# Finer-grained drain of the last graph: split attention input, projection and final store, and neighbour scores taken straight from the turned state

A Trainium2 kernel in raw Bass, reviewed for correctness before it was run.

## The reference

~~~python
import numpy as np
import jax
import jax.numpy as jnp
def _softmax(x, axis=-1):
    return jax.nn.softmax(x, axis=axis)
def _gelu(x):
    return jax.nn.gelu(x, approximate=True)
def _silu(x):
    return jax.nn.silu(x)
def _sigmoid(x):
    return jax.nn.sigmoid(x)
def _layernorm(x, axis=-1, eps=1e-05):
    m = jnp.mean(x, axis=axis, keepdims=True)
    v = jnp.var(x, axis=axis, keepdims=True)
    return (x - m) / jnp.sqrt(v + eps)
def _scatter_add(tgt, idx, src, axis=0):
    return tgt.at[idx].add(src)
def _segment_sum(src, seg, n):
    return jax.ops.segment_sum(src, seg, n)
kernel_name = 'mk_adj_preln_d2_adj_r2_6b0c4a'
def setup_inputs(seed: int=0):
    np.random.seed(seed)
    _w = jnp.asarray
    def _rec_inputs():
        import jax
        import jax.numpy as jnp
        _gk = jax.random.key(seed)
        x = -0.0002928 + 1 * jax.random.normal(jax.random.fold_in(_gk, 1), (16, 512, 128), jnp.float32)
        _a = jax.random.bernoulli(jax.random.fold_in(_gk, 2), 0.015625, (16, 512, 512))
        adj = _a.astype(jnp.int32)
        return (x, adj)
    x, adj = _rec_inputs()
    def _L0_gnn_setup():
        import jax, jax.numpy as jnp
        import numpy as np
        OUT = 128
        NUM_LAYERS = 3
        def _gru_cell(inp, h, w_ih, w_hh, b_ih, b_hh):
            gi = inp @ w_ih.T + b_ih
            gh = h @ w_hh.T + b_hh
            i_r, i_z, i_n = jnp.split(gi, 3, axis=-1)
            h_r, h_z, h_n = jnp.split(gh, 3, axis=-1)
            r = jax.nn.sigmoid(i_r + h_r)
            z = jax.nn.sigmoid(i_z + h_z)
            n = jnp.tanh(i_n + r * h_n)
            return (1.0 - z) * n + z * h
        key = jax.random.key(seed)
        ks = jax.random.split(key, 8)
        B, N, D = (32, 256, 128)
        x = jax.random.normal(ks[0], (B, N, D), dtype=jnp.float32)
        adj = jax.random.randint(ks[1], (B, N, N), 0, 2, dtype=jnp.int32)
        s = 1.0 / np.sqrt(OUT)
        weight = jax.random.uniform(ks[2], (NUM_LAYERS, OUT, OUT), jnp.float32, -s, s)
        w_ih = jax.random.uniform(ks[3], (3 * OUT, OUT), jnp.float32, -s, s)
        w_hh = jax.random.uniform(ks[4], (3 * OUT, OUT), jnp.float32, -s, s)
        b_ih = jax.random.uniform(ks[5], (3 * OUT,), jnp.float32, -s, s)
        b_hh = jax.random.uniform(ks[6], (3 * OUT,), jnp.float32, -s, s)
        return {'x': x, 'adj': adj, 'weight': weight, 'w_ih': w_ih, 'w_hh': w_hh, 'b_ih': b_ih, 'b_hh': b_hh}
    _L0_gnn_all = _L0_gnn_setup()
    _L0_gnn_in = {k: v for k, v in _L0_gnn_all.items() if k in ('weight', 'w_ih', 'w_hh', 'b_ih', 'b_hh')}
    del _L0_gnn_all
    def _L1_gnn_setup():
        import jax, jax.numpy as jnp
        import numpy as np
        B, S, DIN, DOUT = (8, 1024, 128, 128)
        ALPHA = 0.2
        NEG = -9000000000000000.0
        key = jax.random.key(seed)
        k1, k2, k3, k4 = jax.random.split(key, 4)
        x = jax.random.normal(k1, (B, S, DIN), dtype=jnp.float32)
        adj = jax.random.randint(k2, (B, S, S), 0, 2, dtype=jnp.int32)
        limW = float(np.sqrt(6.0 / (DIN + DOUT)))
        lima = float(np.sqrt(6.0 / (2 * DOUT + 1)))
        W = jax.random.uniform(k3, (DOUT, DIN), jnp.float32, -limW, limW)
        a = jax.random.uniform(k4, (1, 2 * DOUT), jnp.float32, -lima, lima)
        return {'x': x, 'adj': adj, 'W': W, 'a': a}
    _L1_gnn_all = _L1_gnn_setup()
    _L1_gnn_in = {k: v for k, v in _L1_gnn_all.items() if k in ('W', 'a')}
    del _L1_gnn_all
    return {'x': x, 'adj': adj, 'L0_gnn_weight': _L0_gnn_in['weight'], 'L0_gnn_w_ih': _L0_gnn_in['w_ih'], 'L0_gnn_w_hh': _L0_gnn_in['w_hh'], 'L0_gnn_b_ih': _L0_gnn_in['b_ih'], 'L0_gnn_b_hh': _L0_gnn_in['b_hh'], 'L1_gnn_W': _L1_gnn_in['W'], 'L1_gnn_a': _L1_gnn_in['a']}
def reference(x, adj, L0_gnn_weight, L0_gnn_w_ih, L0_gnn_w_hh, L0_gnn_b_ih, L0_gnn_b_hh, L1_gnn_W, L1_gnn_a):
    import jax
    import jax.numpy as jnp
    def _L0_gnn_ref(x, adj, weight, w_ih, w_hh, b_ih, b_hh):
        import jax, jax.numpy as jnp
        import numpy as np
        OUT = 128
        NUM_LAYERS = 3
        def _gru_cell(inp, h, w_ih, w_hh, b_ih, b_hh):
            gi = inp @ w_ih.T + b_ih
            gh = h @ w_hh.T + b_hh
            i_r, i_z, i_n = jnp.split(gi, 3, axis=-1)
            h_r, h_z, h_n = jnp.split(gh, 3, axis=-1)
            r = jax.nn.sigmoid(i_r + h_r)
            z = jax.nn.sigmoid(i_z + h_z)
            n = jnp.tanh(i_n + r * h_n)
            return (1.0 - z) * n + z * h
        A = (adj != 0).astype(x.dtype)
        h = x
        L = weight.shape[0]
        for i in range(L):
            m = jnp.einsum('bnd,de->bne', h, weight[i])
            aggr = jnp.einsum('bst,bsd->btd', A, m)
            h = _gru_cell(aggr, h, w_ih, w_hh, b_ih, b_hh)
        return h
    def _L1_gnn_ref(x, adj, W, a):
        import jax, jax.numpy as jnp
        import numpy as np
        B, S, DIN, DOUT = (8, 1024, 128, 128)
        ALPHA = 0.2
        NEG = -9000000000000000.0
        h = jnp.einsum('bsf,of->bso', x, W)
        a1 = a[0, :DOUT]
        a2 = a[0, DOUT:]
        f_i = h @ a1
        f_j = h @ a2
        e = f_i[:, :, None] + f_j[:, None, :]
        e = jnp.where(e >= 0, e, ALPHA * e)
        att = jnp.where(adj > 0, e, NEG)
        att = jax.nn.softmax(att, axis=2)
        h_prime = jnp.einsum('bij,bjo->bio', att, h)
        return h_prime
    h = jnp.maximum(_layernorm(x, axis=-1), 0.0)
    x = x + _L0_gnn_ref(h, adj, L0_gnn_weight, L0_gnn_w_ih, L0_gnn_w_hh, L0_gnn_b_ih, L0_gnn_b_hh)
    h = jnp.maximum(_layernorm(x, axis=-1), 0.0)
    x = x + _L1_gnn_ref(h, adj, L1_gnn_W, L1_gnn_a)
    return x
_drawn_inputs = setup_inputs
def setup_inputs(seed=0):
    import zlib
    import numpy as np
    out = dict(_drawn_inputs(seed))
    spreads = {}
    factors = {}
    for name, (base, spread) in spreads.items():
        noise = np.random.default_rng([zlib.crc32(name.encode()), seed]).standard_normal(out[name].shape)
        drawn = base * np.exp(spread * noise) if base else spread * noise
        out[name] = jnp.asarray(drawn.astype(out[name].dtype))
    for name, factor in factors.items():
        out[name] = (out[name] * factor).astype(out[name].dtype)
    return out
~~~

## The kernel before

This version passed the check below.

Parts that the change does not touch are left out, as marked.

~~~python
from contextlib import ExitStack
import concourse.bass as bass
from concourse import mybir
F32 = mybir.dt.float32
F32R = mybir.dt.float32r
BF16 = mybir.dt.bfloat16
I32 = mybir.dt.int32
ALU = mybir.AluOpType
ACT = mybir.ActivationFunctionType
P = 128
RING = 4
EPS = 1e-5
SLOPE = 0.2
NEG = -2.0 ** 53
def graph_block(nc, x, adj, inner, outer, out):
    B, _, C, D = x.shape
    N = C * P
    LAYERS = 3
    assert D == P and LAYERS == 3 and C == 4
    GA, GB = LAYERS, LAYERS + 1
    ITERATIONS = B + GB
    def on(i, place):
        return not isinstance(i, int) or 0 <= i - place < B
    def through(i, s):
        if isinstance(i, int):
            return sum(on(j, t) for j in range(i + 1) for t in (2, 1, 0) if j < i or t >= s)
        return i * 3 - s
    def before(i, s):
        return through(i, s) - on(i, s) if isinstance(i, int) else i * 3 - s - 1
    def steps_before(i, s):
        return not isinstance(i, int) or before(i, s) > 0
    def last_step(i):
        return isinstance(i, int) and i == ITERATIONS - 3
    def gru_done(i):
        return isinstance(i, int) and i == ITERATIONS - 2
    with ExitStack() as ctx:
        def sb(name, shape, dt=F32):
            return ctx.enter_context(nc.sbuf_tensor(name, shape, dt))
        def bank(name):
            return ctx.enter_context(nc.psum_tensor(name, [P, 512], F32))
        def sem(name):
            return ctx.enter_context(nc.semaphore(name))
        ident = sb("ident", [P, P])
        halves = sb("halves", [P, C])
        inner_in = sb("inner_in", [P, (LAYERS + 3) * D])
        outer_in = sb("outer_in", [P, 3 * D + (D + 2) + D + 8])
        wihT, wlT = inner_in[:, 0:3 * D], inner_in[:, 3 * D:]
        whhT, wT = outer_in[:, 0:3 * D], outer_in[:, 3 * D:4 * D + 2]
        w_in, vecs = outer_in[:, 4 * D + 2:5 * D + 2], outer_in[:, 5 * D + 2:]
        whh_hi = sb("whh_hi", [P, 3 * D], F32R)
        whh_lo = sb("whh_lo", [P, 3 * D], F32R)
        wi_hi = sb("wi_hi", [P, LAYERS, 3 * D], F32R)
        wi_lo = sb("wi_lo", [P, LAYERS, 3 * D], F32R)
        bsum = sb("bsum", [P, 3])
        bias = sb("bias", [P, 3])
        adj_raw = sb("adj_raw", [P, 2, C, N], I32)
        x_ring = sb("x_ring", [P, RING, C, D])
# ... lines 58 to 87 left out
        h2n = sb("h2n", [P, C, D])
        h2T = sb("h2T", [P, N])
        hp = sb("hp", [P, RING, C, D + 2])
        g = sb("g", [P, 2, C, N])
        gmax = sb("gmax", [P, 2, C])
# ... lines 93 to 101 left out
        probT = sb("probT", [P, C, C, P])
        out_sb = [sb("out_sb", [P, C, D]), inner_in[:, 0:C * D].rearrange("p (c d) -> p c d", c=C)]
        X, R, Z, HN, IN = (bank(n) for n in ("X", "R", "Z", "HN", "IN"))
        G0, G1, G2 = (bank(n) for n in ("G0", "G1", "G2"))
        inner_loaded, outer_loaded = sem("inner_loaded"), sem("outer_loaded")
        stored = [sem(f"stored{j}") for j in range(2)]
        x_loaded = [sem(f"x_loaded{j}") for j in range(2)]
        adj_loaded = [sem(f"adj_loaded{j}") for j in range(2)]
# ... lines 110 to 130 left out
        g_turned, x2_done, st2_done, mv2_done = (sem(n) for n in ("g_turned", "x2_done", "st2_done", "mv2_done"))
        eps2_done, rstd2_done, x2c_done, h2n_done = (sem(n) for n in ("eps2_done", "rstd2_done", "x2c_done", "h2n_done"))
        h2_turned, h2T_done, fj_mm, hp_mm = (sem(n) for n in ("h2_turned", "h2T_done", "fj_mm", "hp_mm"))
        hp_done, g_done, top_done, ltop_done, nb_done = (sem(n) for n in ("hp_done", "g_done", "top_done", "ltop_done", "nb_done"))
        exp_done, prob_done, prob_turned, probT_done = (sem(n) for n in ("exp_done", "prob_done", "prob_turned", "probT_done"))
        att_mm, rsum_done, out_done = sem("att_mm"), sem("rsum_done"), sem("out_done")
        last_probT_done = sem("last_probT_done")
        block = ctx.enter_context(nc.Block())
        @block.sync
        def _(sp):
            def load_weights():
                sp.dma_start(outer_in[:], outer).then_inc(outer_loaded, 16)
                sp.dma_start(inner_in[:], inner).then_inc(inner_loaded, 16)
            def load_x(i, k):
                if i >= RING:
                    sp.wait_ge(x2_done, i - GA)
                if i >= 2:
                    sp.wait_ge(x_loaded[i % 2], i // 2 * 16)
                sp.dma_start(x_ring[:, k], x[i]).then_inc(x_loaded[i % 2], 16)
            def load_adjacency(i, k):
                if i >= 2:
                    sp.wait_ge(A_done, i - 1)
                    sp.wait_ge(neg_done, i - 1)
                    sp.wait_ge(adj_loaded[i % 2], i // 2 * 16)
                sp.dma_start(adj_raw[:, k % 2], adj[i]).then_inc(adj_loaded[i % 2], 16)
            def store(j):
                sp.wait_ge(out_done, (j + 1) * C)
                sp.dma_start(out[j], out_sb[j % 2][:]).then_inc(stored[j % 2], 16)
            load_x(0, 0)
            load_adjacency(0, 0)
            load_weights()
            for i in range(1, ITERATIONS + 1):
                if on(i, 0):
                    load_x(i, i % RING)
                    load_adjacency(i, i % RING)
                if on(i, GB + 1):
                    store(i - (GB + 1))
            for j in range(2):
                sp.wait_ge(stored[j], B // 2 * 16)
        @block.gpsimd
        def _(pool):
            pool.memset(ident[:], 0.0).then_inc(ident_zero, 1)
            pool.memset(halves[:], -0.5)
            pool.wait_ge(ident_zero, 1)
            pool.affine_select(out=ident[:], in_=ident[:], compare_op=ALU.not_equal, fill=1.0, base=0,
                               pattern=[[-1, P]], channel_multiplier=1).then_inc(consts, 1)
            def norm_scale(i, k):
                if on(i, 0):
                    pool.wait_ge(mv1_done, (i + 1) * C)
                    if i > 0:
                        pool.wait_ge(h0_done, i * C)
                    pool.tensor_scalar(ve1[:], mv1[:, :, 1], EPS, 0.25, ALU.add, ALU.mult).then_inc(eps1_done, 1)
                    pool.wait_ge(eps1_done, i + 1)
                    pool.tensor_tensor(rstd1[:], ve1[:], halves[:], ALU.pow).then_inc(rstd1_done, 1)
                    pool.wait_ge(rstd1_done, i + 1)
                    pool.tensor_tensor(mr1[:], mv1[:, :, 0], rstd1[:], ALU.mult).then_inc(mr1_done, 1)
                    pool.wait_ge(mr1_done, i + 1)
                    pool.tensor_scalar(off1[:], mr1[:], -1.0, None, ALU.mult).then_inc(off1_done, 1)
            def natural_low0(i, k):
                if on(i, 0):
# ... lines 191 to 199 left out
            def centre2(i, k):
                if on(i, GA) and not last_step(i) and not gru_done(i):
                    pool.wait_ge(mv2_done, (i - (GA - 1)) * C)
                    pool.tensor_tensor(x2c[:], x2[:, i % 3], mv2[:, :, 0:1].broadcast_to([P, C, D]),
                                       ALU.subtract).then_inc(x2c_done, 1)
            def scale2(i, k):
                if on(i, GA):
                    pool.wait_ge(mv2_done, (i - (GA - 1)) * C)
                    pool.tensor_scalar(ve2[:], mv2[:, :, 1], EPS, None, ALU.add).then_inc(eps2_done, 1)
                    pool.wait_ge(eps2_done, i - (GA - 1))
                    pool.tensor_tensor(rstd2[:], ve2[:], halves[:], ALU.pow).then_inc(rstd2_done, 1)
            def normed2(i, k):
                if on(i, GA) and not last_step(i) and not gru_done(i):
                    pool.wait_ge(x2c_done, i - (GA - 1))
                    pool.wait_ge(rstd2_done, i - (GA - 1))
                    pool.tensor_tensor(h2n[:], x2c[:], rstd2[:].rearrange("p (c o) -> p c o", o=1).broadcast_to([P, C, D]),
                                       ALU.mult).then_inc(h2n_done, 1)
            def full(i):
                centre2(i - 1, (i - 1) % RING)
# ... lines 219 to 254 left out
        def _(act):
            def wi_high(l):
                act.wait_ge(wi_made[l], 1)
                act.activation(wi_hi[:, l], (G0, G1, G2)[l][:, 0:3 * D], ACT.Identity, scale=0.5).then_inc(wi_hi_done[l], 1)
            def normed(i, k):
                if on(i, 0):
                    act.wait_ge(off1_done, i + 1)
                    for c in range(C):
                        act.activation(h0[:, c], x_ring[:, k, c], ACT.Relu, bias=off1[:, c:c + 1],
                                       scale=rstd1[:, c:c + 1]).then_inc(h0_done, 1)
            def natural_high0(i, k):
# ... lines 266 to 288 left out
            def own_candidate(i, k, s):
                if on(i, s):
                    act.wait_ge(hn_mm, through(i, s))
                    if steps_before(i, s):
                        act.wait_ge(rv_done, before(i, s))
                    if not steps_before(i, s):
                        act.wait_ge(bias_done, 1)
                    act.activation(hnb[:], HN[:], ACT.Identity, bias=bias[:, 2:3]).then_inc(hnb_done, 1)
            def reset_gate(i, k, s):
                if on(i, s):
                    act.wait_ge(r_mm, through(i, s))
                    if steps_before(i, s):
                        act.wait_ge(rv_done, before(i, s))
                    if not steps_before(i, s):
                        act.wait_ge(bias_done, 1)
                    act.activation(tr[:], R[:], ACT.Tanh, bias=bias[:, 0:1], scale=0.5).then_inc(tr_done, 1)
            def update_gate(i, k, s):
                if on(i, s):
                    act.wait_ge(z_mm, through(i, s))
                    if steps_before(i, s):
                        act.wait_ge(fresh_done, before(i, s))
                    if not steps_before(i, s):
                        act.wait_ge(bias_done, 1)
                    act.activation(tz[:], Z[:], ACT.Tanh, bias=bias[:, 1:2], scale=0.5).then_inc(tz_done, 1)
            def candidate(i, k, s):
                if on(i, s):
                    act.wait_ge(npre_done, through(i, s))
                    if steps_before(i, s):
                        act.wait_ge(h_done, before(i, s))
                    act.activation(gn[:], npre[:], ACT.Tanh, bias=vecs[:, 2:3]).then_inc(gn_done, 1)
            def attention_input(i, k):
                if on(i, GA):
                    act.wait_ge(h2_turned, i - (GA - 1))
                    act.activation(h2T[:], (Z if gru_done(i) else G0)[:], ACT.Relu).then_inc(h2T_done, 1)
            def values(i, k):
                if on(i, GA):
                    act.wait_ge(hp_mm, i - (GA - 1))
                    three_own, last_own = (X, IN) if gru_done(i) else (X, HN) if last_step(i) else (G1, G2)
                    act.copy(hp[:, k, 0:C - 1], three_own[:, 0:(C - 1) * (D + 2)])
                    act.copy(hp[:, k, C - 1], last_own[:, 0:D + 2]).then_inc(hp_done, 1)
            def exps(i, k, c):
                if on(i, GB):
                    if c == 0:
                        act.wait_ge(nb_done, (i - (GB - 1)) * 2)
                    if c == 2 and gru_done(i - 1):
                        act.wait_ge(nb_done, (i - (GB - 2)) * 2)
                    if c >= 2:
                        act.wait_ge(prob_done, (i - GB) * C + (c - 1))
                    act.activation(e1[:, c % 2], g[:, k % 2, c], ACT.Exp, bias=nb1[:, k % 2, c:c + 1])
                    act.activation(e2[:, c % 2], g[:, k % 2, c], ACT.Exp, bias=nb2[:, k % 2, c:c + 1], scale=SLOPE).then_inc(exp_done, 1)
            def turned_prob(i, k, c):
                if on(i, GB) and not gru_done(i - 1):
                    act.wait_ge(prob_turned, (i - GB) * C + (c + 1))
                    act.copy(probT[:, c], G1[:]).then_inc(probT_done, 1)
            def full(i):
# ... lines 344 to 373 left out
                state_high(i, i % RING, 2)
                attention_input(i, i % RING)
            normed(0, 0)
            first_state(0, 0)
# ... lines 378 to 471 left out
            state_high(4, 0, 2)
            attention_input(4, 0)
            for i in range(5, 16):
                full(i)
# ... lines 476 to 496 left out
            turned_prob(16, 0, 3)
            attention_input(16, 0)
            update_gate(16, 0, 1)
            candidate(16, 0, 1)
            values(16, 0)
            state_high(16, 0, 2)
            natural_high(16, 0, 2)
            exps(17, 1, 0)
            exps(17, 1, 1)
            neighbours_high(17, 1, 2)
            exps(17, 1, 2)
            own_candidate(17, 1, 2)
            reset_gate(17, 1, 2)
            attention_input(17, 1)
            update_gate(17, 1, 2)
            candidate(17, 1, 2)
            values(17, 1)
            turned_prob(17, 1, 0)
            exps(17, 1, 3)
            turned_prob(17, 1, 1)
            turned_prob(17, 1, 2)
            exps(18, 2, 0)
            turned_prob(17, 1, 3)
            exps(18, 2, 1)
            turned_prob(18, 2, 0)
            attention_input(18, 2)
            exps(18, 2, 2)
            values(18, 2)
            turned_prob(18, 2, 1)
            exps(18, 2, 3)
            turned_prob(18, 2, 2)
            exps(19, 3, 0)
            turned_prob(18, 2, 3)
            exps(19, 3, 1)
            exps(19, 3, 2)
            exps(19, 3, 3)
        @block.vector
        def _(dve):
            def whh_high():
                dve.wait_ge(outer_loaded, 16)
                dve.tensor_scalar(whh_hi[:, 0:2 * D], whhT[:, 0:2 * D], 0.5, None, ALU.mult)
                dve.tensor_scalar(whh_hi[:, 2 * D:], whhT[:, 2 * D:], 0.25, None, ALU.mult).then_inc(whh_hi_done, 1)
            def whh_low():
                dve.wait_ge(whh_hi_done, 1)
                dve.scalar_tensor_tensor(out=whh_lo[:, 0:2 * D], in0=whhT[:, 0:2 * D], scalar=0.5,
                                         in1=whh_hi[:, 0:2 * D].bitcast(F32), op0=ALU.mult, op1=ALU.subtract)
                dve.scalar_tensor_tensor(out=whh_lo[:, 2 * D:], in0=whhT[:, 2 * D:], scalar=0.25,
# ... lines 544 to 550 left out
            def wi_low(l):
                dve.wait_ge(wi_hi_done[l], 1)
                dve.scalar_tensor_tensor(out=wi_lo[:, l], in0=(G0, G1, G2)[l][:, 0:3 * D], scalar=0.5, in1=wi_hi[:, l].bitcast(F32),
                                         op0=ALU.mult, op1=ALU.subtract).then_inc(wi_lo_done[l], 1)
            def attention_vectors():
                dve.wait_ge(wa_made, 1)
                dve.tensor_copy(wT[:, D:D + 2], Z[:, 0:2]).then_inc(wa_done, 1)
            def x_stats(i, k):
                if on(i, 0):
# ... lines 560 to 635 left out
            def new_state(i, k, s):
                if on(i, s):
                    dve.wait_ge(fresh_done, through(i, s))
                    dve.wait_ge(kept_done, through(i, s))
                    if s == LAYERS - 1 and on(i, GA):
                        dve.wait_ge(g_turned, i - (GA - 1))
                    dve.scalar_tensor_tensor(out=hT[s + 1][:], in0=kept[:], scalar=0.5, in1=fresh[:], op0=ALU.mult,
                                             op1=ALU.subtract).then_inc(h_done, 1)
            def residual(i, k):
                if on(i, GA):
                    dve.wait_ge(g_turned, i - (GA - 1))
                    own = R if gru_done(i) else G0
                    dve.scalar_tensor_tensor(out=x2[:, i % 3], in0=own[:].rearrange("p (c d) -> p c d", c=C), scalar=0.5,
                                             in1=x_ring[:, (k + 1) % RING], op0=ALU.mult, op1=ALU.add).then_inc(x2_done, 1)
            def x2_stats(i, k):
                if on(i, GA):
                    dve.wait_ge(x2_done, i - (GA - 1))
                    for c in range(C):
                        dve.bn_stats(st2[:, c], x2[:, i % 3, c]).then_inc(st2_done, 1)
            def x2_mean(i, k):
                if on(i, GA):
                    dve.wait_ge(st2_done, (i - (GA - 1)) * C)
                    for c in range(C):
                        dve.bn_aggr(mv2[:, c], st2[:, c]).then_inc(mv2_done, 1)
            def normed2(i, k):
                if last_step(i) or gru_done(i):
                    dve.wait_ge(mv2_done, (i - (GA - 1)) * C)
                    dve.wait_ge(rstd2_done, i - (GA - 1))
                    for c in range(C):
                        nd = dve.tensor_scalar(h2n[:, c], x2[:, i % 3, c], mv2[:, c, 0:1], rstd2[:, c:c + 1], ALU.subtract, ALU.mult)
                    nd.then_inc(h2n_done, 1)
            def scores(i, k, lo=0, hi=C):
                if on(i, GB):
                    dve.wait_ge(fj_mm, i - (GB - 1))
                    for c in range(lo, hi):
                        dve.tensor_tensor_reduce(out=g[:, k % 2, c], in0=(HN if gru_done(i - 1) else G0)[:], in1=neg_ring[:, k, c], scale=1.0,
                                                 scalar=-3.0e38, op0=ALU.add, op1=ALU.max,
                                                 accum_out=gmax[:, k % 2, c:c + 1]).then_inc(g_done, 1)
            def offsets(i, k, lo=0, hi=C):
                if on(i, GB):
                    n = i - (GB - 1) + (lo > 0)
                    fi = hp[:, (k + 3) % RING, lo:hi, D]
                    dve.wait_ge(g_done, (i - GB) * C + hi)
                    dve.wait_ge(hp_done, i - (GB - 1))
                    dve.tensor_tensor(top[:, lo:hi], fi, gmax[:, k % 2, lo:hi], ALU.add).then_inc(top_done, 1)
                    dve.wait_ge(top_done, n)
                    dve.scalar_tensor_tensor(out=ltop[:, lo:hi], in0=top[:, lo:hi], scalar=SLOPE, in1=top[:, lo:hi], op0=ALU.mult,
                                             op1=ALU.max).then_inc(ltop_done, 1)
                    dve.wait_ge(ltop_done, n)
                    dve.tensor_tensor(nb1[:, k % 2, lo:hi], fi, ltop[:, lo:hi], ALU.subtract).then_inc(nb_done, 1)
                    dve.scalar_tensor_tensor(out=nb2[:, k % 2, lo:hi], in0=fi, scalar=SLOPE, in1=ltop[:, lo:hi], op0=ALU.mult,
                                             op1=ALU.subtract).then_inc(nb_done, 1)
            def probabilities(i, k, c):
# ... lines 689 to 692 left out
            def turned_prob(i, k, c):
                if gru_done(i - 1):
                    dve.wait_ge(prob_turned, (i - GB) * C + (c + 1))
                    dve.tensor_copy(probT[:, c], (R, Z)[c % 2][:]).then_inc(last_probT_done, 1)
            def output(i, k):
                if on(i, GB):
# ... lines 699 to 702 left out
                    if on(i - 2, GB):
                        dve.wait_ge(stored[i % 2], (i - GB) // 2 * 16)
                    for c in range(C):
                        dve.scalar_tensor_tensor(out=out_sb[i % 2][:, c], in0=(IN if gru_done(i - 1) else G2)[:, c * D:(c + 1) * D], scalar=rsum[:, k % 2, c:c + 1],
                                                 in1=x2[:, (i - 1) % 3, c], op0=ALU.mult, op1=ALU.add).then_inc(out_done, 1)
            def full(i):
                state_low(i - 1, (i - 1) % RING, 2)
# ... lines 710 to 987 left out
        def _(pe):
# ... lines 989 to 996 left out
            def make_wi(l):
                pe.wait_ge(inner_loaded, 16)
                pe.matmul((G0, G1, G2)[l][:, 0:3 * D], wlT[:, l * D:(l + 1) * D], wihT, start=True, stop=True).then_inc(wi_made[l], 1)
            def make_wa():
                pe.wait_ge(outer_loaded, 16)
                pe.matmul(Z[:, 0:2], w_in, vecs[:, 6:8], start=True, stop=True).then_inc(wa_made, 1)
            def three(acc, w_hi, w_lo, v_hi, v_lo, start, stop):
                pe.matmul(acc[:], w_lo, v_hi, start=start, stop=False)
                pe.matmul(acc[:], w_hi, v_lo, start=False, stop=False)
                return pe.matmul(acc[:], w_hi, v_hi, start=False, stop=stop)
            def neighbours(i, k, s):
                if on(i, s):
                    if s == 0:
# ... lines 1010 to 1012 left out
                        pe.wait_ge(hi_done[0], i + 1)
                    else:
                        pe.wait_ge(nat_lo_done[s], i - (s - 1))
                    for c in range(C):
                        for part in (nat_hi, nat_lo):
                            mm = pe.matmul(X[:], part[s][:, c], A_ring[:, (k - s) % RING, c],
                                           start=(c == 0 and part is nat_hi), stop=(c == C - 1 and part is nat_lo))
                    mm.then_inc(agg_mm, 1)
            def from_state(i, k, s, acc):
                if on(i, s):
                    j, used = (2, hnb_done) if acc is HN else (0, tr_done) if acc is R else (1, tz_done)
                    pe.wait_ge(lo_done[s], i - (s - 1 if s else -1))
                    pe.wait_ge(hi_done[s], i - (s - 1 if s else -1))
                    if not steps_before(i, s):
                        pe.wait_ge(whh_lo_done, 1)
                        if acc is Z:
# ... lines 1029 to 1031 left out
                    cols = slice(j * D, (j + 1) * D)
                    mm = three(acc, whh_hi[:, cols], whh_lo[:, cols], hT_hi[s][:], hT_lo[s][:], True, acc is HN)
                    if acc is HN:
                        mm.then_inc(hn_mm, 1)
            def from_neighbours(i, k, s, acc):
                if on(i, s):
                    j, done = (0, r_mm) if acc is R else (1, z_mm) if acc is Z else (2, in_mm)
                    pe.wait_ge(agg_lo_done, through(i, s))
                    if not on(i, s + 1):
                        pe.wait_ge(wi_lo_done[s], 1)
                    if acc is IN and steps_before(i, s):
                        pe.wait_ge(npre_done, before(i, s))
                    cols = slice(j * D, (j + 1) * D)
                    three(acc, wi_hi[:, s, cols], wi_lo[:, s, cols], agg_hi[:], agg_lo[:], acc is IN, True).then_inc(done, 1)
            def turn_input(i, k):
                if on(i, 0):
                    pe.wait_ge(h0_done, (i + 1) * C)
                    if through(i, 1) if isinstance(i, int) else True:
                        pe.wait_ge(agg_lo_done, through(i, 1))
                    for c in range(C):
                        mm = pe.transpose(X[:, c * P:(c + 1) * P], h0[:, c], ident[:])
                    mm.then_inc(turned[0], 1)
            def turn_state(i, k, s):
                if on(i, 1):
                    pe.wait_ge(h_done, through(i - 1, 0) if s == 1 else through(i, 1))
                    pe.wait_ge(agg_lo_done, through(i, 2) if s == 1 else through(i, 0))
                    for c in range(C):
                        mm = pe.transpose(X[:, c * P:(c + 1) * P], hT[s][:, c * P:(c + 1) * P], ident[:])
                    mm.then_inc(turned[s], 1)
            def turn_result(i, k):
                if on(i, GA):
                    pe.wait_ge(h_done, through(i - 1, 2))
                    if on(i, GB) and not gru_done(i):
                        pe.wait_ge(g_done, (i - (GB - 1)) * C)
                    own = R if gru_done(i) else G0
                    for c in range(C):
                        mm = pe.transpose(own[:, c * D:(c + 1) * D], hT[LAYERS][:, c * P:(c + 1) * P], ident[:])
                    mm.then_inc(g_turned, 1)
            def turn_normed(i, k):
                if on(i, GA):
                    pe.wait_ge(h2n_done, i - (GA - 1))
                    own = Z if gru_done(i) else G0
                    for c in range(C):
                        mm = pe.transpose(own[:, c * P:(c + 1) * P], h2n[:, c], ident[:])
                    mm.then_inc(h2_turned, 1)
            def project(i, k):
                if on(i, GA):
                    if last_step(i):
                        pe.wait_ge(agg_lo_done, through(i, 2))
                        pe.wait_ge(hnb_done, through(i, 2))
                    elif on(i, GB) and not gru_done(i):
                        pe.wait_ge(out_done, (i - (GB - 1)) * C)
                        pe.wait_ge(probT_done, (i - (GB - 1)) * C)
                    pe.wait_ge(h2T_done, i - (GA - 1))
                    three_own, last_own = (X, IN) if gru_done(i) else (X, HN) if last_step(i) else (G1, G2)
                    for c in range(C):
                        own = three_own[:, c * (D + 2):(c + 1) * (D + 2)] if c < C - 1 else last_own[:, 0:D + 2]
                        mm = pe.matmul(own, h2T[:, c * P:(c + 1) * P], wT, start=True, stop=True)
                    mm.then_inc(hp_mm, 1)
            def neighbour_terms(i, k):
                if on(i, GB):
                    pe.wait_ge(hp_done, i - (GB - 1))
                    for c in range(C):
                        mm = pe.transpose((HN if gru_done(i - 1) else G0)[:, c * P:(c + 1) * P], hp[:, (k + 3) % RING, c, D + 1:D + 2].broadcast_to([P, P]), ident[:])
                    mm.then_inc(fj_mm, 1)
            def turn_prob(i, k, c):
                if on(i, GB):
                    pe.wait_ge(prob_done, (i - GB) * C + (c + 1))
                    if c == 0:
                        pe.wait_ge(hp_done, i - (GB - 1))
                        if last_step(i - 1):
                            pe.wait_ge(probT_done, (i - GB) * C)
                    elif not gru_done(i - 1):
                        pe.wait_ge(probT_done, (i - GB) * C + c)
                    elif c >= 2:
                        pe.wait_ge(last_probT_done, c - 1)
                    own = G1 if not gru_done(i - 1) else R if c % 2 == 0 else Z
                    for j in range(C):
                        mm = pe.transpose(own[:, j * P:(j + 1) * P], prob[:, c, j * P:(j + 1) * P], ident[:])
                    mm.then_inc(prob_turned, 1)
            def attend(i, k, c):
                if on(i, GB):
                    if gru_done(i - 1):
                        pe.wait_ge(last_probT_done, c + 1)
                    else:
                        pe.wait_ge(probT_done, (i - GB) * C + (c + 1))
                    pe.wait_ge(hp_done, i - (GB - 1))
                    if last_step(i - 1):
                        pe.wait_ge(out_done, (i - GB) * C)
                    own = IN if gru_done(i - 1) else G2
                    for j in range(C):
                        mm = pe.matmul(own[:, c * D:(c + 1) * D], probT[:, c, j], hp[:, (k + 3) % RING, j, 0:D],
                                       start=(j == 0), stop=(j == C - 1))
                    mm.then_inc(att_mm, 1)
            def full(i):
                from_state(i - 1, (i - 1) % RING, 0, Z)
                from_neighbours(i - 1, (i - 1) % RING, 0, Z)
                project(i - 1, (i - 1) % RING)
                neighbours(i, i % RING, 2)
                from_state(i, i % RING, 2, R)
                from_state(i, i % RING, 2, Z)
                neighbour_terms(i, i % RING)
                from_state(i, i % RING, 2, HN)
                from_neighbours(i, i % RING, 2, R)
                from_neighbours(i, i % RING, 2, Z)
# ... lines 1137 to 1140 left out
                neighbours(i, i % RING, 1)
                from_state(i, i % RING, 1, HN)
                from_state(i, i % RING, 1, Z)
                turn_prob(i, i % RING, 0)
# ... lines 1145 to 1151 left out
                turn_prob(i, i % RING, 2)
                from_state(i, i % RING, 0, HN)
                neighbours(i, i % RING, 0)
                attend(i, i % RING, 2)
                turn_prob(i, i % RING, 3)
                from_state(i, i % RING, 0, R)
                turn_normed(i, i % RING)
                from_neighbours(i, i % RING, 0, R)
                attend(i, i % RING, 3)
# ... lines 1161 to 1271 left out
            from_state(4, 0, 0, R)
            turn_normed(4, 0)
            from_neighbours(4, 0, 0, R)
            attend(4, 0, 3)
# ... lines 1276 to 1280 left out
            from_neighbours(15, 3, 0, Z)
            project(15, 3)
            neighbours(16, 0, 2)
            neighbour_terms(16, 0)
            from_state(16, 0, 2, R)
            from_state(16, 0, 2, HN)
            from_state(16, 0, 2, Z)
            from_neighbours(16, 0, 2, R)
# ... lines 1289 to 1292 left out
            neighbours(16, 0, 1)
            from_state(16, 0, 1, HN)
            turn_prob(16, 0, 0)
            from_state(16, 0, 1, R)
# ... lines 1297 to 1303 left out
            attend(16, 0, 2)
            turn_normed(16, 0)
            attend(16, 0, 3)
            from_neighbours(16, 0, 1, IN)
            from_neighbours(16, 0, 1, Z)
            project(16, 0)
            neighbour_terms(17, 1)
            turn_state(16, 0, 2)
            idle(17, 2, 5)
            from_state(17, 1, 2, Z)
            turn_result(17, 1)
            from_state(17, 1, 2, R)
            neighbours(17, 1, 2)
            turn_prob(17, 1, 0)
            from_state(17, 1, 2, HN)
            from_neighbours(17, 1, 2, R)
            from_neighbours(17, 1, 2, IN)
            turn_normed(17, 1)
            from_neighbours(17, 1, 2, Z)
            project(17, 1)
            neighbour_terms(18, 2)
            attend(17, 1, 0)
            turn_result(18, 2)
            turn_prob(17, 1, 1)
            attend(17, 1, 1)
            turn_prob(17, 1, 2)
            attend(17, 1, 2)
            turn_prob(17, 1, 3)
            turn_prob(18, 2, 0)
            turn_normed(18, 2)
            attend(17, 1, 3)
            project(18, 2)
            turn_prob(18, 2, 1)
            neighbour_terms(19, 3)
            turn_prob(18, 2, 2)
            attend(18, 2, 0)
            attend(18, 2, 1)
            turn_prob(18, 2, 3)
            attend(18, 2, 2)
            attend(18, 2, 3)
            turn_prob(19, 3, 0)
            turn_prob(19, 3, 1)
            attend(19, 3, 0)
            turn_prob(19, 3, 2)
            attend(19, 3, 1)
            turn_prob(19, 3, 3)
            attend(19, 3, 2)
            attend(19, 3, 3)
INPUTS = ["x", "adj", "L0_gnn_weight", "L0_gnn_w_ih", "L0_gnn_w_hh", "L0_gnn_b_ih", "L0_gnn_b_hh", "L1_gnn_W", "L1_gnn_a"]
def kernel(**inputs):
    import numpy as np
    import concourse.bacc as bacc
    from concourse.bass_utils import run_bass_kernel_spmd
    x, adj, weight, w_ih, w_hh, b_ih, b_hh, W, a = (np.asarray(inputs[name]) for name in INPUTS)
    B, N, D = x.shape
    C = N // P
    def by_partition(v):
        return np.ascontiguousarray(v.reshape(B, C, P, -1).transpose(0, 2, 1, 3))
    inner = np.concatenate([w_ih.T] + [w.T for w in weight], axis=1)
    vectors = np.concatenate([b_ih, b_hh, a[0]]).reshape(8, D).T
# ... lines 1364 to 1366 left out
    for name, v in (("x", by_partition(x)), ("adj", by_partition(adj)), ("inner", inner), ("outer", outer)):
        v = np.ascontiguousarray(v)
        arrays[f"in_{name}"] = v
        args.append(nc.dram_tensor(f"in_{name}", v.shape, mybir.dt.from_np(v.dtype), kind="ExternalInput").ap())
    args.append(nc.dram_tensor("out_x", (B, P, C, D), F32, kind="ExternalOutput").ap())
    graph_block(nc, *args)
    result = run_bass_kernel_spmd(nc, [arrays], core_ids=[0]).results[0]["out_x"]
    return np.ascontiguousarray(result.reshape(B, P, C, D).transpose(0, 2, 1, 3).reshape(B, N, D))
~~~

## The change

The change shortens the tail of the pipeline, where the last graph has no other work to hide behind. For iteration 18 the normalised state is turned, passed through Relu and projected in two halves, so that PE's transposes and ACT's Relu start on chunks 0 and 1 while chunks 2 and 3 are still being made. For the last two graphs the broadcast neighbour term comes from one matmul of a broadcast weight column with `h2T`, so it no longer waits for the projected values to be copied out. The last result is stored chunk by chunk as each chunk is finished.

~~~diff
--- before.py
+++ after.py
@@ -32,8 +32,10 @@
     def last_step(i):
         return isinstance(i, int) and i == ITERATIONS - 3
     def gru_done(i):
         return isinstance(i, int) and i == ITERATIONS - 2
+    def h2T_parts(i, hi=C):
+        return i - GA + (1 if not gru_done(i) else 1 if hi < C else 2)
     with ExitStack() as ctx:
         def sb(name, shape, dt=F32):
             return ctx.enter_context(nc.sbuf_tensor(name, shape, dt))
         def bank(name):
@@ -153,10 +155,15 @@
                     sp.wait_ge(neg_done, i - 1)
                     sp.wait_ge(adj_loaded[i % 2], i // 2 * 16)
                 sp.dma_start(adj_raw[:, k % 2], adj[i]).then_inc(adj_loaded[i % 2], 16)
             def store(j):
-                sp.wait_ge(out_done, (j + 1) * C)
-                sp.dma_start(out[j], out_sb[j % 2][:]).then_inc(stored[j % 2], 16)
+                if j < B - 1:
+                    sp.wait_ge(out_done, (j + 1) * C)
+                    sp.dma_start(out[j], out_sb[j % 2][:]).then_inc(stored[j % 2], 16)
+                else:
+                    for c in range(C):
+                        sp.wait_ge(out_done, j * C + c + 1)
+                        sp.dma_start(out[j][:, c], out_sb[j % 2][:, c]).then_inc(stored[j % 2], 16)
             load_x(0, 0)
             load_adjacency(0, 0)
             load_weights()
             for i in range(1, ITERATIONS + 1):
@@ -165,9 +172,9 @@
                     load_adjacency(i, i % RING)
                 if on(i, GB + 1):
                     store(i - (GB + 1))
             for j in range(2):
-                sp.wait_ge(stored[j], B // 2 * 16)
+                sp.wait_ge(stored[j], (B // 2 + j * (C - 1)) * 16)
         @block.gpsimd
         def _(pool):
             pool.memset(ident[:], 0.0).then_inc(ident_zero, 1)
             pool.memset(halves[:], -0.5)
@@ -315,12 +322,12 @@
                     act.wait_ge(npre_done, through(i, s))
                     if steps_before(i, s):
                         act.wait_ge(h_done, before(i, s))
                     act.activation(gn[:], npre[:], ACT.Tanh, bias=vecs[:, 2:3]).then_inc(gn_done, 1)
-            def attention_input(i, k):
+            def attention_input(i, k, lo=0, hi=C):
                 if on(i, GA):
-                    act.wait_ge(h2_turned, i - (GA - 1))
-                    act.activation(h2T[:], (Z if gru_done(i) else G0)[:], ACT.Relu).then_inc(h2T_done, 1)
+                    act.wait_ge(h2_turned, h2T_parts(i, hi))
+                    act.activation(h2T[:, lo * P:hi * P], (Z if gru_done(i) else G0)[:, lo * P:hi * P], ACT.Relu).then_inc(h2T_done, 1)
             def values(i, k):
                 if on(i, GA):
                     act.wait_ge(hp_mm, i - (GA - 1))
                     three_own, last_own = (X, IN) if gru_done(i) else (X, HN) if last_step(i) else (G1, G2)
@@ -518,9 +525,10 @@
             exps(18, 2, 0)
             turned_prob(17, 1, 3)
             exps(18, 2, 1)
             turned_prob(18, 2, 0)
-            attention_input(18, 2)
+            attention_input(18, 2, 0, 2)
+            attention_input(18, 2, 2, 4)
             exps(18, 2, 2)
             values(18, 2)
             turned_prob(18, 2, 1)
             exps(18, 2, 3)
@@ -662,9 +670,10 @@
                     dve.wait_ge(mv2_done, (i - (GA - 1)) * C)
                     dve.wait_ge(rstd2_done, i - (GA - 1))
                     for c in range(C):
                         nd = dve.tensor_scalar(h2n[:, c], x2[:, i % 3, c], mv2[:, c, 0:1], rstd2[:, c:c + 1], ALU.subtract, ALU.mult)
-                    nd.then_inc(h2n_done, 1)
+                        if c == C - 1 or (gru_done(i) and c == C // 2 - 1):
+                            nd.then_inc(h2n_done, 1)
             def scores(i, k, lo=0, hi=C):
                 if on(i, GB):
                     dve.wait_ge(fj_mm, i - (GB - 1))
                     for c in range(lo, hi):
@@ -1066,34 +1075,39 @@
                     own = R if gru_done(i) else G0
                     for c in range(C):
                         mm = pe.transpose(own[:, c * D:(c + 1) * D], hT[LAYERS][:, c * P:(c + 1) * P], ident[:])
                     mm.then_inc(g_turned, 1)
-            def turn_normed(i, k):
+            def turn_normed(i, k, lo=0, hi=C):
                 if on(i, GA):
-                    pe.wait_ge(h2n_done, i - (GA - 1))
+                    pe.wait_ge(h2n_done, h2T_parts(i, hi))
                     own = Z if gru_done(i) else G0
-                    for c in range(C):
+                    for c in range(lo, hi):
                         mm = pe.transpose(own[:, c * P:(c + 1) * P], h2n[:, c], ident[:])
                     mm.then_inc(h2_turned, 1)
-            def project(i, k):
+            def project(i, k, lo=0, hi=C):
                 if on(i, GA):
                     if last_step(i):
                         pe.wait_ge(agg_lo_done, through(i, 2))
                         pe.wait_ge(hnb_done, through(i, 2))
                     elif on(i, GB) and not gru_done(i):
                         pe.wait_ge(out_done, (i - (GB - 1)) * C)
                         pe.wait_ge(probT_done, (i - (GB - 1)) * C)
-                    pe.wait_ge(h2T_done, i - (GA - 1))
+                    pe.wait_ge(h2T_done, h2T_parts(i, hi))
                     three_own, last_own = (X, IN) if gru_done(i) else (X, HN) if last_step(i) else (G1, G2)
-                    for c in range(C):
+                    for c in range(lo, hi):
                         own = three_own[:, c * (D + 2):(c + 1) * (D + 2)] if c < C - 1 else last_own[:, 0:D + 2]
                         mm = pe.matmul(own, h2T[:, c * P:(c + 1) * P], wT, start=True, stop=True)
-                    mm.then_inc(hp_mm, 1)
+                    if hi == C:
+                        mm.then_inc(hp_mm, 1)
             def neighbour_terms(i, k):
-                if on(i, GB):
+                if last_step(i - 1) or gru_done(i - 1):
+                    pe.wait_ge(h2T_done, h2T_parts(i - 1))
+                    pe.matmul((HN if gru_done(i - 1) else G0)[:], wT[:, D + 1:D + 2].broadcast_to([P, P]), h2T[:],
+                              start=True, stop=True).then_inc(fj_mm, 1)
+                elif on(i, GB):
                     pe.wait_ge(hp_done, i - (GB - 1))
                     for c in range(C):
-                        mm = pe.transpose((HN if gru_done(i - 1) else G0)[:, c * P:(c + 1) * P], hp[:, (k + 3) % RING, c, D + 1:D + 2].broadcast_to([P, P]), ident[:])
+                        mm = pe.transpose(G0[:, c * P:(c + 1) * P], hp[:, (k + 3) % RING, c, D + 1:D + 2].broadcast_to([P, P]), ident[:])
                     mm.then_inc(fj_mm, 1)
             def turn_prob(i, k, c):
                 if on(i, GB):
                     pe.wait_ge(prob_done, (i - GB) * C + (c + 1))
@@ -1329,13 +1343,15 @@
             turn_prob(17, 1, 2)
             attend(17, 1, 2)
             turn_prob(17, 1, 3)
             turn_prob(18, 2, 0)
-            turn_normed(18, 2)
+            turn_normed(18, 2, 0, 2)
+            turn_normed(18, 2, 2, 4)
             attend(17, 1, 3)
-            project(18, 2)
+            neighbour_terms(19, 3)
+            project(18, 2, 0, 2)
+            project(18, 2, 2, 4)
             turn_prob(18, 2, 1)
-            neighbour_terms(19, 3)
             turn_prob(18, 2, 2)
             attend(18, 2, 0)
             attend(18, 2, 1)
             turn_prob(18, 2, 3)
~~~

## The check

The check is the build for the chip, then a run in the instruction-level simulator with its race detector on. The run must end, and the outputs must be finite and agree with the reference within bounds. The ways it can end:

A. it passes
B. a data race: two accesses to the same memory (SBUF, PSUM or DRAM) that nothing orders, a PSUM bank conflict among them
C. a semaphore race: a wait that different increments can meet, or an increment or clear that is not ordered with a wait and can change what the wait sees
D. deadlock or hang: instructions wait on each other for ever, whether the build finds the cycle, the simulator stops, or the run times out
E. NaN or inf turns up in an output or on the way
F. wrong values: finite, but they differ from the reference by more than the check allows
G. a read of memory that was never written or still holds another tile's data, or an access out of bounds
H. the build refuses the kernel: no space, an operand or instruction that the hardware rules do not allow, or a check of the builder such as low-precision accumulation
I. the chip stops the program with an error

## The review, before the run

Constants: B=16, C=4, GA=3, GB=4, ITERATIONS=20. `last_step` is i=17 and `gru_done` is i=18.

**Semaphore counts**
- `h2T_parts(i)` equals the old `i - (GA - 1)` everywhere except i=18, where it gives 16 for the first half and 17 for the second.
- `h2n_done` reaches 15 by i=17. The DVE then adds one at c=1 and one at c=3, giving 16 and 17.
- `h2_turned` and `h2T_done` each receive two increments at i=18, giving 16 and 17.
- `hp_mm` is raised only under `if hi == C`, so it reaches 16 as `values(18)` expects.
- `fj_mm` is 15 after `neighbour_terms(18)` and 16 after `neighbour_terms(19)`.
- `stored[1]` receives 7 whole stores plus 4 quarters, which is 11·16. The final wait is (8+3)·16. Four DMAs share the semaphore in flight, but that wait needs all of them. The DVE wait for 112 precedes `out_done` 61, so it also precedes their issue.

**Neighbour matmul**
- `wT[:, D + 1:D + 2].broadcast_to([P, P])` as lhsT against `h2T[:]` gives f_j of column n on every partition, in the old chunk order.
- Operands are fp32 and the output is 512 columns, one bank. The old transpose also took a zero-step stationary operand.
- G0 at i=18: `attention_input(17)` has read it once `h2T_done` is 15. Its earlier DVE reads ended before `turn_result(17)` and `turn_normed(17)`.
- HN at i=19: ACT issues `values(17)` before `attention_input(18)`, so `h2T_done` 17 covers that read.
- `g` slot reuse: `exps(16)` and `exps(17)` precede the corresponding `attention_input` calls in ACT order.
- `offsets` still waits on `hp_done` itself.

**SBUF reuse**
- `attention_input(18)` overwrites `h2T` after `h2_turned` 16. PE raises that after `project(17)` and `neighbour_terms(18)`.
- `h2n` halves are disjoint, and each is signalled by its last writer.
- `project(18, 2, 0, 2)` follows a wait for 17, so both halves of `h2T` are ready.
- Store quarters read finished chunks only, while the DVE writes other chunks.

**Deadlock**
- Moving `neighbour_terms(19, 3)` ahead of `project` adds only a wait on the two Relu parts. Those need `turn_normed`, which PE has already issued. No cycle appears.

**PSUM bank Z at iteration 18, the least trusted place**
- At i=18 both turn halves use `own = Z`. PE transposes chunks 0 and 1 into `Z[:, 0:256]` and raises `h2_turned` to 16.
- ACT is then released and reads `Z[:, 0:256]` through `act.activation(h2T[:, lo * P:hi * P], ...)`.
- PE goes straight to `turn_normed(18, 2, 2, 4)`. Its only wait is `pe.wait_ge(h2n_done, h2T_parts(i, hi))`, which the DVE satisfies. It then writes `Z[:, 256:512]`.
- Nothing makes PE wait for ACT's first read. `h2T_done` 16 is not waited on between the two turns.
- The columns are disjoint, but bank and partitions are the same: 512 fp32 is exactly one 2 KiB bank.
- The Trainium skill's PSUM page says a TensorE write beside a ScalarE read of one bank and quadrant collides even at disjoint columns, and that ordering must be by bank.
- The overlap is real in time. The second half of `h2n` is two small DVE operations behind the first, while ACT's read covers 256 columns plus fixed latency. If PE arrives late, its second pair follows the first back to back.
- Before the change, one `h2_turned` increment after all four transposes separated writer and reader. The visible older code uses banks as whole units: `turn_prob` alternates R and Z at the end, and `project` waits for every reader of its banks.
- A detector that sees only overlapping bytes would let this through, which is the main route to a pass.

**Numerics**
- The new f_j is the same fp32 dot product, and no precision is lost.

Chances: A 31, B 60, C 4, D 1, E 0.5, F 1, G 0.5, H 1.5, I 0.5.

Forecast: B.

## The result

The version failed with a data race.

~~~text
PsumBankConflict: PSUM bank conflict (core 0): Activation READ(Z) and the earlier PE WRITE(Z) both use PSUM bank 2, partitions 0-31, and nothing orders them: the earlier instruction is PE instruction #2177 and engine Activation is only synchronized with PE instructions through #2175. Two engines may not access one 2048-byte PSUM bank within the same 32-partition quadrant at the same time, reads included and whether or not their bytes overlap (here partitions 0-127 on PE and 0-127 on Activation): the bank is one single-ported RAM per partition and the hardware does not arbitrate. On trn2 the NEFF runs to completion and NRT reports TRAINIUM_NC_ERROR_TYPE_PSUM_COLLISION (NRT_EXEC_COMPLETED_WITH_ERR, code 1004), a colliding read can return corrupted data and a colliding Activation or DVE write is mostly dropped; measured for every pairing of a PE write, an Activation read or write and a DVE read or write in one block, clean across quadrants and across banks. Order the two with a semaphore wait, or put them on different banks. (neuron-cc's scheduler fences such pairs, in a pass concourse does not run; Tile serializes the accesses to each PSUM bank.)
Prior Instruction I-7286 :  PE Matmult out=[dt.float32@Z_set+384:[[512, 128], [1, 128]]] in=[dt.float32@ident_set:[[128, 128], [1, 128]], dt.float32@h2n_set+384:[[512, 128], [1, 128]]] start_tensor_calc=True stop_tensor_calc=True is_transpose=True tile_size=(128, 128) tile_position=(0, 0)  update:S[h2_turned]++1
Current Instruction I-1839 : ACT Activation wait:S[h2_turned]>=16 out=[dt.float32@h2T_set:[[512, 128], [1, 256]]] in=[dt.float32@Z_set:[[512, 128], [1, 256]], 0, 1, 0] func=ActivationFunctionType.Relu  update:S[h2T_done]++1
~~~

## The repair

A later version passed the same check. Against the failing version:

~~~diff
--- before.py
+++ after.py
@@ -320,19 +320,19 @@
             def candidate(i, k, s):
                 if on(i, s):
                     act.wait_ge(npre_done, through(i, s))
                     if steps_before(i, s):
                         act.wait_ge(h_done, before(i, s))
                     act.activation(gn[:], npre[:], ACT.Tanh, bias=vecs[:, 2:3]).then_inc(gn_done, 1)
             def attention_input(i, k, lo=0, hi=C):
                 if on(i, GA):
                     act.wait_ge(h2_turned, h2T_parts(i, hi))
-                    act.activation(h2T[:, lo * P:hi * P], (Z if gru_done(i) else G0)[:, lo * P:hi * P], ACT.Relu).then_inc(h2T_done, 1)
+                    act.activation(h2T[:, lo * P:hi * P], ((Z if lo == 0 else R) if gru_done(i) else G0)[:, lo * P:hi * P], ACT.Relu).then_inc(h2T_done, 1)
             def values(i, k):
                 if on(i, GA):
                     act.wait_ge(hp_mm, i - (GA - 1))
                     three_own, last_own = (X, IN) if gru_done(i) else (X, HN) if last_step(i) else (G1, G2)
                     act.copy(hp[:, k, 0:C - 1], three_own[:, 0:(C - 1) * (D + 2)])
                     act.copy(hp[:, k, C - 1], last_own[:, 0:D + 2]).then_inc(hp_done, 1)
             def exps(i, k, c):
                 if on(i, GB):
                     if c == 0:
@@ -1073,19 +1073,19 @@
                     if on(i, GB) and not gru_done(i):
                         pe.wait_ge(g_done, (i - (GB - 1)) * C)
                     own = R if gru_done(i) else G0
                     for c in range(C):
                         mm = pe.transpose(own[:, c * D:(c + 1) * D], hT[LAYERS][:, c * P:(c + 1) * P], ident[:])
                     mm.then_inc(g_turned, 1)
             def turn_normed(i, k, lo=0, hi=C):
                 if on(i, GA):
                     pe.wait_ge(h2n_done, h2T_parts(i, hi))
-                    own = Z if gru_done(i) else G0
+                    own = (Z if lo == 0 else R) if gru_done(i) else G0
                     for c in range(lo, hi):
                         mm = pe.transpose(own[:, c * P:(c + 1) * P], h2n[:, c], ident[:])
                     mm.then_inc(h2_turned, 1)
             def project(i, k, lo=0, hi=C):
                 if on(i, GA):
                     if last_step(i):
                         pe.wait_ge(agg_lo_done, through(i, 2))
                         pe.wait_ge(hnb_done, through(i, 2))
                     elif on(i, GB) and not gru_done(i):
~~~

## Which parts matter

Each of these was run through the same check:

- only the part of the repair at lines 329 to 329 (from `act.activation(h2T[:, lo * P:hi * P], (Z if gru_done(i) else G0)[:, lo`) of the failing version: failed with a data race, as before
- only the part of the repair at lines 1082 to 1082 (from `own = Z if gru_done(i) else G0`) of the failing version: gave wrong values ("output 0 (16, 512, 128): relative error 7.743e-02 (under 2e-2 is asked for); farthest at (15, 169, 122): -0.7867735624313354 for 1.8198270797729492")

## Why

**The fault.** For iteration 18 the change splits the transposes of `h2n` and the Relu that evacuates them into halves. Both halves stay in one PSUM bank. On the PE side the line is `own = Z if gru_done(i) else G0`. On the ACT side the source is `(Z if gru_done(i) else G0)[:, lo * P:hi * P]`. `Z` is `[P, 512]` in F32, which is exactly one 2 KiB bank over all partitions.

**Order of events.**
- `turn_normed(18, 2, 0, 2)` waits for `h2n_done` 16, transposes chunks 0 and 1 into `Z[:, 0:256]`, and raises `h2_turned` to 16.
- `turn_normed(18, 2, 2, 4)` follows at once on PE. Its only wait is `h2n_done` 17, which the DVE meets. It writes `Z[:, 256:384]` and `Z[:, 384:512]`.
- `attention_input(18, 2, 0, 2)` waits for `h2_turned` 16 and reads `Z[:, 0:256]`.

The value 16 orders ACT behind PE's work up to the transpose of chunk 1, and no further. PE does not wait for `h2T_done` between its two halves, so nothing orders ACT's read with the transposes of chunks 2 and 3.

The message fits this step by step. The PE instruction writes `Z_set+384` from `h2n_set+384`, which is chunk 3. The ACT instruction waits for `S[h2_turned]>=16` and reads 256 columns. PE #2177 as chunk 3 and #2175 as chunk 1 leave #2176 for chunk 2. The columns are disjoint, but the rule goes by bank and quadrant.

Before the change, `h2_turned` rose once, after all four transposes, so ACT's read followed every write.

**The repair.** Both changed lines put the second half in `R`: `(Z if lo == 0 else R) if gru_done(i) else G0`. ACT can then read `Z` while PE writes `R`. This is a cure, since the two accesses no longer share a bank.

`R` is free at that point. Its last contents come from `turn_result(18, 2)`, read by the DVE in `residual`. That read precedes `x2_done`, the statistics and `h2n_done` 17, for which PE waits. The next write to `R`, in `turn_prob(19, 3, 0)`, follows `neighbour_terms(19, 3)`, where PE waits for `h2T_done` 17, so ACT has finished with both banks.

**The partial runs show that both lines are needed.**
- With only the ACT line, PE still writes both halves to `Z` while ACT reads its first half there. That run failed with a data race, as before.
- With only the PE line, no bank conflict was reported. ACT's second half still reads `Z[:, 256:512]`, while the new transposes are in `R`. By the shown PE order the last writer of those columns was `from_neighbours(17, 1, 2, Z)`, so finite stale numbers enter `h2T`. The result was wrong by 7.743e-02, worst in graph 15, the one that iteration 18 handles here.

The split store, the new `neighbour_terms` matmul, the split `project` and the `h2T_parts` counts are untouched by the repair and pass with it.

A wait for `h2T_done` 16 before the second pair of transposes should also order the bank, at the cost of the overlap (not run). The evidence does not say how often the two accesses would meet in time on a chip.

## On a chip

Yes, it can do harm wherever the two accesses meet in time. The Trainium skill's page "PSUM — Partial Sum Buffer" reports that a TensorE write beside a ScalarE read of one bank and quadrant raised the collision error on trn2 even at disjoint columns, with the run ending in status 1004 and the read mostly returning wrong data. No run shown puts this kernel on a chip, so whether these instructions would overlap in a given run is not known.

## The review in hindsight

The review was right, and it named both the bank and the missing wait. The deciding step was to ask what PE waits for before the second half, and to find only `pe.wait_ge(h2n_done, h2T_parts(i, hi))`, with no wait for ACT. It then judged the pair by bank and not by column: "512 fp32 is exactly one 2 KiB bank."

One sentence went further than the code allows: "The overlap is real in time." No durations were worked out. The tool lists the chunk 3 transpose as the earlier instruction and objects that nothing orders the two, which does not establish an overlap. The missing order was enough for the forecast.

The remark that a detector of overlapping bytes would let this through was a fair doubt. The tool's message settles it: it counts accesses "whether or not their bytes overlap".

## What to carry to other kernels

When a produce-and-evacuate step through PSUM is split into halves, check the reverse order too: after the first half is signalled, does the producer write the same bank again while the other engine reads it? Disjoint columns do not help, because the unit is bank by 32-partition quadrant. If the halves go to different banks, check who last read and who next writes the second bank, and change writer and reader together: here one line alone left the race, and the other alone gave stale finite values.
